# A change to a kernel

A Trainium2 kernel in Tile. Each change is traced through the code before it is run; then its result is given, and at the end why.

## The inputs

From the reference program:

~~~python
kernel_name = 'mk_adj_ffn_d2_adj_256_29ed36'
~~~

The reference program's inputs, by name, type and shape:

~~~text
x: float32 [2708, 256]
adj: int32 [2708, 2708]
L0_gnn_Wq: float32 [256, 256]
L0_gnn_bq: float32 [256]
L0_gnn_Wk: float32 [256, 256]
L0_gnn_bk: float32 [256]
L0_gnn_Wv: float32 [256, 256]
L0_gnn_bv: float32 [256]
L0_ffn_Wr: float32 [256, 8]
L0_ffn_br: float32 [8]
L0_ffn_ln_g: float32 [8, 256]
L0_ffn_ln_b: float32 [8, 256]
L0_ffn_W1: float32 [8, 256, 1024]
L0_ffn_b1: float32 [8, 1024]
L0_ffn_W2: float32 [8, 1024, 256]
L0_ffn_b2: float32 [8, 256]
L1_gnn_W_fc: float32 [256, 256]
L1_gnn_b_fc: float32 [256]
L1_gnn_w_att: float32 [512]
L1_gnn_b_att: float32 []
L1_ffn_gate_w: float32 [256, 8]
L1_ffn_gate_b: float32 [8]
L1_ffn_W1: float32 [8, 256, 512]
L1_ffn_b1: float32 [8, 512]
L1_ffn_W2: float32 [8, 512, 256]
L1_ffn_b2: float32 [8, 256]
~~~

## The kernel

This version passes the check below. Parts that the changes do not touch are left out, as marked.

~~~python
from contextlib import ExitStack
from functools import partial
import concourse.bass as bass
import concourse.tile as tile
from concourse import mybir
from concourse.masks import make_identity
from concourse._compat import with_exitstack
F32 = mybir.dt.float32
I32 = mybir.dt.int32
FP8 = mybir.dt.float8e4
U32 = mybir.dt.uint32
BF16 = mybir.dt.bfloat16
AF = mybir.ActivationFunctionType
ALU = mybir.AluOpType
AX = mybir.AxisListType
PSUM = bass.MemoryType.PSUM
P = 128
N = 2708
D = 256
DC = D // P
E = 8
BN = 512
EPS = 1e-5
NT = (N + P - 1) // P
ROWS = [min(P, N - t * P) for t in range(NT)]
BLOCKS = [
# ... lines 27 to 29 left out
GROUP = 4
BIG = 32768.0
LAG = 2
LAG1 = 3
GROUPS = [6, 6, 4, 3, 3]
FULL_AFTER = {16: 24}
SURE = -(-2 * N // P)
CAP = (NT + 1) * P
SLOTS = (2 * N - E) // P + E
RING = 4
OFTEN = (46, 48)
AHEAD = 3
DROW = D + 2
FAR = 1 << 20
IDLE = E * CAP
@with_exitstack
def adj_ffn_kernel(ctx: ExitStack, tc: tile.TileContext, a: dict, out: bass.AP):
    nc = tc.nc
    const = ctx.enter_context(tc.tile_pool(name="const", bufs=1))
    small = ctx.enter_context(tc.tile_pool(name="small", bufs=4))
    rows = ctx.enter_context(tc.tile_pool(name="rows", bufs=3))
    routing = ctx.enter_context(tc.tile_pool(name="routing", bufs=4))
    dram = ctx.enter_context(tc.tile_pool(name="dram", bufs=1, space=bass.MemoryType.DRAM))
    misc = ctx.enter_context(tc.tile_pool(name="misc", bufs=2, space=PSUM))
    ctx.enter_context(tc.manual_schedule(engines={mybir.EngineType.SP}))
    ident = const.tile([P, P], F32, name="ident")
    make_identity(nc, ident)
    minus_half = const.tile([P, 2], F32, name="minus_half")
    nc.gpsimd.memset(minus_half, -0.5)
    minus_big = const.tile([P, P], BF16, name="minus_big")
    nc.vector.tensor_scalar(minus_big, ident, -BIG, None, ALU.mult)
    ones = const.tile([P, P], BF16, name="ones")
    nc.gpsimd.memset(ones, 1.0)
    before = const.tile([P, P], BF16, name="before")
    nc.gpsimd.affine_select(
        before, ones, pattern=[[1, P]], base=0, channel_multiplier=-1,
        compare_op=ALU.is_gt, fill=0.0,
    )
    once_twice = const.tile([P, 2, 2], F32, name="once_twice")
    for i, value in enumerate((1.0, 1.0 + EPS, EPS, EPS * EPS)):
        nc.gpsimd.memset(once_twice[:, i // 2, i % 2 : i % 2 + 1], value)
    ints = const.tile([P, 1 + E], I32, name="ints")
    part = const.tile([P, 1], F32, name="part")
    nc.gpsimd.iota(ints[:, :1], pattern=[[0, 1]], base=0, channel_multiplier=1)
    nc.vector.tensor_copy(part, ints[:, :1])
    unit = const.tile([P, E], F32, name="unit")
    nc.gpsimd.memset(unit, 1.0)
    expert_ids = const.tile([P, E], F32, name="expert_ids")
    nc.gpsimd.iota(ints[:, 1 : 1 + E], pattern=[[1, E]], base=0, channel_multiplier=0)
    nc.vector.tensor_copy(expert_ids, ints[:, 1 : 1 + E])
    whole_i = const.tile([P, NT + 1], I32, name="whole_i")
    whole = const.tile([P, NT + 1], F32, name="whole")
    nc.gpsimd.iota(whole_i, pattern=[[P, NT + 1]], base=0, channel_multiplier=0)
    nc.vector.tensor_copy(whole, whole_i)
    regions = const.tile([P, E], F32, name="regions")
    nc.vector.tensor_scalar(regions, expert_ids, float(CAP), None, ALU.mult)
    token = const.tile([P, NT], I32, name="token")
    nc.gpsimd.iota(token, pattern=[[P, NT]], base=0, channel_multiplier=1)
    nobody = const.tile([P, DROW], F32, name="nobody")
    nc.vector.memset(nobody, 0.0)
    nobody_i = const.tile([P, 1], I32, name="nobody_i")
    nc.gpsimd.iota(nobody_i, pattern=[[0, 1]], base=N, channel_multiplier=1)
    nc.vector.tensor_copy(nobody.bitcast(I32)[:, D : D + 1], nobody_i)
    def load_bcast(name, n, c0=0):
        t = const.tile([P, n], F32, name=f"{name}_b")
        nc.gpsimd.dma_start(t, a[name][c0 : c0 + n].partition_broadcast(P))
        return t
    bq = const.tile([P, DC], F32, name="bq")
    nc.gpsimd.dma_start(bq, a["L0_gnn_bq"])
    bv_b = load_bcast("L0_gnn_bv", D)
    br_b = load_bcast("L0_ffn_br", E)
    gb_b = load_bcast("L1_ffn_gate_b", E)
    bfc_b = load_bcast("L1_gnn_b_fc", D)
    wdst_b = load_bcast("L1_gnn_w_att", D, D)
    def load_dmajor(pool, name, n, eng=None):
        t = pool.tile([P, DC, n], F32, name=f"{name}_w")
        (eng or nc.sync).dma_start(t, a[name].rearrange("(c p) n -> p c n", p=P))
        return t
    wr = load_dmajor(const, "L0_ffn_Wr", E, nc.gpsimd)
    wg = load_dmajor(const, "L1_ffn_gate_w", E, nc.gpsimd)
    wfc = const.tile([P, DC, D + 1], F32, name="wfc")
    nc.gpsimd.dma_start(wfc[:, :, :D], a["L1_gnn_W_fc"].rearrange("(c p) n -> p c n", p=P))
    for c in range(DC):
        junk = small.tile([P, D], F32, name="junk", bufs=1)
        nc.vector.scalar_tensor_tensor(
            junk, wfc[:, c, :D], 1.0, wdst_b,
            op0=ALU.mult, op1=ALU.mult, accum_out=wfc[:, c, D : D + 1],
        )
    def norm_stats(src, r):
        st = small.tile([P, 6], F32, name="ln_st")
        mv = small.tile([P, 2], F32, name="ln_mv")
        rs = small.tile([P, 2, 2], F32, name="ln_rs")
        nc.vector.bn_stats(st[:r], src)
        nc.vector.bn_aggr(mv[:r], st[:r])
        nc.vector.scalar_tensor_tensor(
            rs[:r, 0], once_twice[:r, 0], mv[:r, 1:2], once_twice[:r, 1],
            op0=ALU.mult, op1=ALU.add,
        )
        nc.gpsimd.tensor_tensor(rs[:r, 1], rs[:r, 0], minus_half[:r], ALU.pow)
        return mv[:r, 0:1], rs[:r, 1, 0:1], rs[:r, 1, 1:2]
    def normed(dst, src, mean, factor):
        nc.vector.tensor_scalar(dst, src, mean, factor, op0=ALU.subtract, op1=ALU.mult)
    def to_columns(dst, src, r):
        tp = misc.tile([P, GROUP, P], F32, name="misc")
        for c in range(DC):
            nc.tensor.transpose(tp[:, c, :r], src[:, c * P : (c + 1) * P], ident[:r, :r])
        nc.scalar.copy(dst, tp[:, :DC, :r])
    def all_sum(pool, sums, w, name):
        spread = pool.tile([P, DC, P], F32, name="spread")
        nc.vector.tensor_copy(spread, sums.unsqueeze(2).to_broadcast([P, DC, P]))
        ps = misc.tile([P, GROUP, P], F32, name="misc").rearrange("p g n -> p (g n)")
        for c in range(DC):
            nc.tensor.matmul(
                ps[:, :D], spread[:, c, :], w[:, c, :D], start=(c == 0), stop=(c == DC - 1)
            )
        total = const.tile([P, D], F32, name=name)
        nc.vector.tensor_copy(total, ps[:, :D])
        return total
    def over_sum(raw, r, total):
        z = small.tile([P, 3], F32, name="z")
        nc.vector.tensor_scalar(z[:r, 0:1], raw[:r, D : D + 1], 0.0, None, ALU.is_equal)
        nc.vector.scalar_tensor_tensor(
            z[:r, 1:2], z[:r, 0:1], float(N), raw[:r, D : D + 1], op0=ALU.mult, op1=ALU.add
        )
        nc.vector.reciprocal(z[:r, 2:3], z[:r, 1:2])
        nc.vector.scalar_tensor_tensor(
            raw[:r, :D], total[:r], z[:r, 0:1], raw[:r, :D], op0=ALU.mult, op1=ALU.add
        )
        return z[:r, 2:3]
    class Line:
        def __init__(self, gap):
            self.gap, self.waiting, self.running, self.since = gap, [], [], gap
        def add(self, steps):
            self.waiting.append(steps)
        def step(self):
            self.since += 1
            if self.waiting and self.since >= self.gap:
                self.running.append(self.waiting.pop(0))
                self.since = 0
            self.running = [s for s in self.running if next(s, self) is not self]
        def busy(self):
            return bool(self.waiting or self.running)
        def finish(self):
            while self.busy():
                self.step()
    def layer0_attention(line):
        with ExitStack() as scope, ExitStack() as until_last:
            last = len(BLOCKS) - 1
            pool = scope.enter_context(tc.tile_pool(name="att0", bufs=1))
            wide = until_last.enter_context(tc.tile_pool(name="wide0", bufs=2, side="right"))
            ps_acc = scope.enter_context(tc.tile_pool(name="acc0", bufs=4, space=PSUM))
            ps_s = scope.enter_context(tc.tile_pool(name="s0", bufs=2, space=PSUM))
            xnT = pool.tile([P, DC, N], F32, name="xnT")
            v = pool.tile([P, NT, D + 1], F32, name="v")
            nc.gpsimd.memset(v[:, :, D : D + 1], 1.0)
            aT = wide.tile([P, DC, D], F32, name="aT", bufs=1)
            cq = wide.tile([P, DC], F32, name="cq", bufs=1)
            def of_block(b, name, shape, dtype, bufs=None):
                if b < last:
                    return wide.tile(shape, dtype, name=name, bufs=bufs)
                return pool.tile(shape, dtype, name=f"{name}_last", bufs=bufs)
            xin = {}
            def load_x(t):
                xin[t] = rows.tile([P, D], F32, name="xin", bufs=9)
                nc.sync.dma_start(xin[t][: ROWS[t]], a["x"][t * P : t * P + ROWS[t], :])
            def load_mask(b, i, into):
                q = N // 4
                for j, t in enumerate(BLOCKS[b][2]):
                    r = ROWS[t]
                    adj = wide.tile([P, q], I32, name="adj", bufs=4)
                    nc.sync.dma_start(
                        adj[:r], a["adj"][t * P : t * P + r, i * q : (i + 1) * q]
                    )
                    nc.vector.tensor_scalar(
                        into[:r, j, i * q : (i + 1) * q], adj[:r], 0, None, ALU.is_le,
                        saturate=False,
                    )
                    yield
            def mask_of(b):
                n = len(BLOCKS[b][2])
                apart = of_block(b, "apart", [P, n, N], FP8)
                for j, t in enumerate(BLOCKS[b][2]):
                    if ROWS[t] < P:
                        nc.gpsimd.memset(apart[:, j, :], 0.0)
                return apart
            def norm(t):
                r, src = ROWS[t], xin.pop(t)
                mean, factor, _ = norm_stats(src[:r], r)
                xn = rows.tile([P, D], F32, name="xn", bufs=4)
                normed(xn[:r], src[:r], mean, factor)
                return xn
            def prepare(t, xn):
                r = ROWS[t]
                to_columns(xnT[:, :, t * P : t * P + r], xn[:r], r)
                ps = misc.tile([P, GROUP, P], F32, name="misc").rearrange("p g n -> p (g n)")
                for c in range(DC):
                    nc.tensor.matmul(
                        ps[:r, :D], xnT[:, c, t * P : t * P + r], wv[:, c, :],
                        start=(c == 0), stop=(c == DC - 1),
                    )
                nc.scalar.copy(v[:r, t, :D], ps[:r, :D])
            with tc.tile_pool(name="fold", bufs=1, side="right") as fold:
                wq = load_dmajor(fold, "L0_gnn_Wq", D)
                wk = load_dmajor(fold, "L0_gnn_Wk", D)
                load_x(0)
                load_x(1)
                wv = load_dmajor(wide, "L0_gnn_Wv", D)
                for t in range(2, 6):
                    load_x(t)
                first = [norm(t) for t in range(4)]
                flat = []
                for w in (wq, wk):
                    f = fold.tile([P, DC, D], F32, name=f"flat{len(flat)}")
                    for o in range(DC):
                        tp = misc.tile([P, GROUP, P], F32, name="misc")
                        for c in range(DC):
                            nc.tensor.transpose(tp[:, c, :], w[:, c, o * P : (o + 1) * P], ident)
                        nc.scalar.copy(f[:, o, :].rearrange("p (c n) -> p c n", c=DC), tp[:, :DC, :])
                    flat.append(f)
                for j in range(DC):
                    ps = ps_s.tile([P, BN], F32, name="s")
# ... lines 251 to 256 left out
                for d in range(DC):
                    ps = ps_s.tile([P, BN], F32, name="s")
# ... lines 259 to 264 left out
            def queries(b):
                b0, nb, _ = BLOCKS[b]
                g = of_block(b, "g", [P, DC, nb], F32)
                for d in range(DC):
                    ps = misc.tile([P, GROUP, P], F32, name="misc").rearrange("p g n -> p (g n)")
                    for c in range(DC):
                        nc.tensor.matmul(
                            ps[:, :nb], aT[:, c, d * P : (d + 1) * P], xnT[:, c, b0 : b0 + nb],
                            start=(c == 0), stop=(c == DC - 1),
                        )
                    nc.scalar.activation(
                        g[:, d, :nb], ps[:, :nb], AF.Identity, bias=cq[:, d : d + 1]
                    )
                return g
            def scores(b, k, g, apart, mT):
                b0, nb, ts_ = BLOCKS[b]
                kr, k0 = ROWS[k], k * P
                ps = ps_s.tile([P, BN], F32, name="s")
# ... lines 283 to 300 left out
            def attend(b, k, p, accs):
                kr = ROWS[k]
                for j, t in enumerate(BLOCKS[b][2]):
                    r = ROWS[t]
                    nc.tensor.matmul(
                        accs[j][:r], p[:kr, j * P : j * P + r], v[:kr, k, :],
                        start=(k == 0), stop=(k == NT - 1),
                    )
            def finish(t, raw, total):
                r, xr = ROWS[t], xin.pop(t)
                rinv = over_sum(raw, r, total)
                nc.vector.scalar_tensor_tensor(
                    raw[:r, :D], raw[:r, :D], rinv, bv_b[:r], op0=ALU.mult, op1=ALU.add
                )
                neg = rows.tile([P, D], F32, name="neg", bufs=2)
                nc.vector.tensor_scalar(neg[:r], raw[:r, :D], 0.0, None, ALU.min)
                nc.scalar.activation(neg[:r], neg[:r], AF.Exp)
                yield
                nc.vector.scalar_tensor_tensor(
                    neg[:r], neg[:r], -1.0, raw[:r, :D], op0=ALU.add, op1=ALU.max
                )
                x1 = rows.tile([P, D], F32, name="x1")
                nc.vector.tensor_add(x1[:r], neg[:r], xr[:r])
                yield from experts0.route(t, x1)
            def evict(b, accs, total):
                for j, t in enumerate(BLOCKS[b][2]):
                    raw = rows.tile([P, D + 1], F32, name="raw", bufs=6)
                    (nc.scalar.copy if j % 2 else nc.vector.tensor_copy)(
                        raw[: ROWS[t]], accs[j][: ROWS[t]]
                    )
                    line.add(finish(t, raw, total))
            apart = mask_of(0)
            for t in range(4):
                prepare(t, first[t])
            for _ in load_mask(0, 0, apart):
                pass
            g = queries(0)
            late, total, accs = [], None, None
            for b, (b0, nb, ts_) in enumerate(BLOCKS):
                mT = of_block(b, "mT", [P, NT, nb], FP8)
                nc.gpsimd.memset(mT[:, NT - 1, :], 0.0)
                later_mask = iter(())
                if b + 1 < len(BLOCKS):
                    apart_next = mask_of(b + 1)
                    later_mask = (x for i in range(4) for x in load_mask(b + 1, i, apart_next))
                for k in range(NT):
                    if b == 0:
                        if k + 6 < NT:
                            load_x(k + 6)
                        if k % 5 == 0 and k < 15:
                            for _ in load_mask(0, k // 5 + 1, apart):
                                pass
                        if k + 4 < NT:
                            prepare(k + 4, norm(k + 4))
                    j = k - (2 if b == last else NT - 1 - GROUP)
                    if 0 <= j < len(ts_):
                        load_x(ts_[j])
                    late.append((b, k, scores(b, k, g, apart, mT)))
                    if len(late) > LAG:
                        b_, k_, p = late.pop(0)
                        if k_ == 0:
                            accs = [
                                ps_acc.tile([P, D + 1], F32, name="acc") for _ in BLOCKS[b_][2]
# ... lines 364 to 367 left out
                    if b == 0 and k == NT - 1:
                        sums = wide.tile([P, DC], F32, name="sums", bufs=1)
# ... lines 370 to 391 left out
    def layer1_attention(mTs, line):
        with ExitStack() as scope:
            pool = scope.enter_context(tc.tile_pool(name="att1", bufs=2))
            ps_acc = scope.enter_context(tc.tile_pool(name="acc1", bufs=6, space=PSUM))
            parts = pool.tile([P, NT, 3, D + 1], BF16, name="parts", bufs=1)
            nc.gpsimd.memset(parts[:, NT - 1], 0.0)
            sums_of = pool.tile([P, DC, NT], F32, name="sums_of", bufs=1)
            x2s = {}
            def load_x2(t):
                x2s[t] = rows.tile([P, D], F32, name="xin", bufs=9)
                nc.sync.dma_start(x2s[t][: ROWS[t]], xd0[t * P : t * P + ROWS[t], :])
            def normed_rows(t):
                r = ROWS[t]
                load_x2(t)
                x2 = x2s.pop(t)
                mean, factor, _ = norm_stats(x2[:r], r)
                xn = rows.tile([P, D], F32, name="xn", bufs=4)
                normed(xn[:r], x2[:r], mean, factor)
                return xn
            def columns(t, xn):
                r = ROWS[t]
                xT = pool.tile([P, DC, P], F32, name="xT")
                to_columns(xT[:, :, :r], xn[:r], r)
                nc.vector.tensor_reduce(sums_of[:, :, t], xT[:, :, :r], AX.X, ALU.add)
                return xT
            def values(t, xT):
                r = ROWS[t]
                ps = misc.tile([P, GROUP, P], F32, name="misc").rearrange("p g n -> p (g n)")
# ... lines 420 to 424 left out
                e = pool.tile([P, D + 1], F32, name="e", bufs=3)
# ... lines 426 to 428 left out
                rest = pool.tile([P, D + 1], F32, name="rest", bufs=3)
# ... lines 430 to 435 left out
            def attend(ts_, k, accs):
                for t, acc in zip(ts_, accs):
                    r, mT, q0 = ROWS[t], mTs[t // GROUP], t % GROUP * P
                    for i in range(3):
                        nc.tensor.matmul(
                            acc[:r], mT[:, k, q0 : q0 + r], parts[:, k, i],
                            start=(k == 0 and i == 0), stop=(k == NT - 1 and i == 2),
                        )
            def finish(t, raw, total):
                r, x2 = ROWS[t], x2s.pop(t)
                rinv = over_sum(raw, r, total)
                yield
                nc.vector.tensor_add(x2[:r], x2[:r], bfc_b[:r])
                x3 = rows.tile([P, D], F32, name="x1")
                nc.vector.scalar_tensor_tensor(
                    x3[:r], raw[:r, :D], rinv, x2[:r], op0=ALU.mult, op1=ALU.add
                )
                yield from experts1.route(t, x3)
            def evict(ts_, accs, total):
                for j, (t, acc) in enumerate(zip(ts_, accs)):
                    raw = rows.tile([P, D + 1], F32, name="raw", bufs=6)
                    (nc.scalar.copy if j % 2 else nc.vector.tensor_copy)(
                        raw[: ROWS[t]], acc[: ROWS[t]]
                    )
                    line.add(finish(t, raw, total))
# ... lines 461 to 463 left out
            for g, wide in enumerate(GROUPS):
                ts_ = list(range(g0, g0 + wide))
                accs = [ps_acc.tile([P, D + 1], F32, name="acc") for _ in ts_]
                line.gap = NT // wide
                for k in range(NT + (LAG1 if g == 0 else 0)):
                    if g == 0:
                        if k + 2 < NT:
                            ahead.append(normed_rows(k + 2))
                        if k < NT:
                            now = cols
# ... lines 474 to 476 left out
                        if k >= LAG1:
                            attend(ts_, k - LAG1, accs)
                    else:
                        attend(ts_, k, accs)
                        line.step()
                    j = k - (NT - 1 - wide if wide > GROUP else NT // 2)
                    if 0 <= j < wide:
                        load_x2(ts_[j])
                    if g > 0:
                        if not experts1.begun and experts1.routed >= experts1.early:
                            experts1.begin()
                if g == 0:
                    sums = pool.tile([P, DC], F32, name="sums", bufs=1)
                    nc.vector.tensor_reduce(sums, sums_of, AX.X, ALU.add)
                    total = all_sum(pool, sums, wfc, "total1")
                evict(ts_, accs, total)
                g0 += wide
    def pack_weights(name, hidden, own_norm):
        hc = hidden // P
        w2 = DC * hidden
        b2 = w2 + hc * D
        b1 = b2 + D
        ln = b1 + hc
        row = ln + (2 * DC if own_norm else 0)
        packed = dram.tile([E * P, row], F32, name=f"{name}_packed")
        def pack(e):
            to = packed[e * P : (e + 1) * P, :]
            nc.sync.dma_start(
                to[:, :w2].rearrange("p (c h) -> p c h", c=DC),
                a[f"{name}_W1"][e].rearrange("(c p) h -> p c h", p=P),
            )
            nc.sync.dma_start(
                to[:, w2:b2].rearrange("p (f d) -> p f d", f=hc),
                a[f"{name}_W2"][e].rearrange("(f p) d -> p f d", p=P),
            )
            nc.sync.dma_start(to[:, b2:b1], a[f"{name}_b2"][e].partition_broadcast(P))
            nc.sync.dma_start(to[:, b1:ln], a[f"{name}_b1"][:, e, :])
            if own_norm:
                with nc.allow_non_contiguous_dma(reason="a few small vectors"):
                    nc.sync.dma_start(to[:, ln : ln + DC], a[f"{name}_ln_g"][:, :, e])
                    nc.sync.dma_start(to[:, ln + DC : row], a[f"{name}_ln_b"][:, :, e])
        background.extend(partial(pack, e) for e in range(E))
        return packed, hc, w2, b2, b1, ln, row
    class Experts:
        def __init__(self, layer, hidden, packed_weights, w_gate, gate_bias, own_norm, xd, disp, early):
            self.hidden, self.packed_weights, self.own_norm = hidden, packed_weights, own_norm
            self.w_gate, self.gate_bias, self.xd, self.disp = w_gate, gate_bias, xd, disp
            self.seen = const.tile([P, E], BF16, name=f"seen{layer}")
            nc.vector.memset(self.seen, 0.0)
            self.routed, self.begun = 0, False
            self.written = []
            self.groups = [f"written{layer}", f"late{layer}", f"apart{layer}", f"after{layer}"]
            self.early = early
            n = FULL_AFTER[early]
            runs = [(0, 0, n // RING), (n, 0, -(-(SURE - n) // RING))]
            self.number = const.tile([P, SLOTS, 2], F32, name=f"number{layer}")
            number_i = const.tile([P, SLOTS], I32, name=f"number_i{layer}")
            for s0, c0, size in runs:
                nc.gpsimd.iota(
                    number_i[:, s0 : s0 + size * RING], pattern=[[1, size], [size, RING]], base=c0,
                    channel_multiplier=0,
                )
            s0 = n + runs[1][2] * RING
            nc.gpsimd.iota(
                number_i[:, s0:], pattern=[[1, SLOTS - s0]], base=s0 - n, channel_multiplier=0
            )
            nc.vector.tensor_copy(self.number[:, :, 0], number_i)
            nc.vector.tensor_scalar(
                self.number[:, :, 1], self.number[:, :, 0], float(P), None, ALU.mult
            )
        def other_rows(self, start, late=True):
            groups = [self.groups[0]] if late else []
            if self.begun:
                groups.append(self.groups[1])
            for group in groups:
                tc.declare_no_dep(start.ins, group=group, reason="other rows of disp")
                tc.add_to_no_dep_group(group, start.ins)
            if late:
                self.written.append(start.ins)
        def beside_early(self, start):
            if self.begun:
                tc.declare_no_dep(start.ins, group=self.groups[2], reason="other rows of xd")
                tc.add_to_no_dep_group(self.groups[3], start.ins)
        def behind_written(self, start):
            for ins in self.written:
                tc.add_manual_dep(
                    start.ins, ins.name,
                    mybir.DependencyInfo(
                        mybir.DependencyClass.Sync, mybir.DependencyReason.DATA
                    ),
                    reason="rows of disp",
                )
            self.written = []
        def route(self, t, x):
            own_norm, xd, disp, seen = self.own_norm, self.xd, self.disp, self.seen
            w_gate, gate_bias = self.w_gate, self.gate_bias
            r = ROWS[t]
            rows2 = [routing.tile([P, DROW], F32, name=f"row{j}") for j in range(2)]
            mean, once, twice = norm_stats(x[:r], r)
            yield
            self.beside_early(nc.sync.dma_start(xd[t * P : t * P + r, :], x[:r]))
            if own_norm:
                xt = rows.tile([P, D], F32, name="xn", bufs=4)[:r]
                normed(xt, x[:r], mean, once)
                normed(rows2[0][:r, :D], x[:r], mean, twice)
            else:
                xt = rows2[0][:r, :D]
                normed(xt, x[:r], mean, once)
            nc.gpsimd.tensor_copy(
                rows2[0].bitcast(I32)[:r, D : D + 1], token[:r, t : t + 1]
            )
            nc.vector.tensor_copy(rows2[1][:r, : D + 1], rows2[0][:r, : D + 1])
            yield
            gT = routing.tile([P, DC, P], F32, name="gT", bufs=2)
            to_columns(gT[:, :, :r], xt, r)
            yield
            ps = misc.tile([P, GROUP, P], F32, name="misc").rearrange("p g n -> p (g n)")
# ... lines 594 to 598 left out
            lg = small.tile([P, E], F32, name="lg")
            nc.vector.tensor_add(lg[:r], ps[:r, :E], gate_bias[:r])
            best = small.tile([P, E], F32, name="best")
            which = small.tile([P, E], U32, name="which")
# ... lines 603 to 605 left out
            p = small.tile([P, E], F32, name="p")
            den = small.tile([P, 2], F32, name="den")
            nc.vector.tensor_scalar(p[:r], best[:r], best[:r, 0:1], None, ALU.subtract)
            nc.scalar.activation(p[:r, :k], p[:r, :k], AF.Exp, accum_out=den[:r, 0:1])
            hot = small.tile([P, 2, E], F32, name="hot")
# ... lines 611 to 614 left out
            sel = small.tile([P, E], BF16, name="sel")
# ... lines 616 to 620 left out
            ps = misc.tile([P, GROUP, P], F32, name="misc").rearrange("p g n -> p (g n)")
# ... lines 622 to 628 left out
            at = small.tile([P, E], F32, name="at")
# ... lines 630 to 634 left out
            to = small.tile([P, 2], I32, name="to")
            with nc.allow_low_precision("whole numbers below 2**24"):
                nc.vector.tensor_reduce(to[:r], hot[:r], AX.X, ALU.add)
            for j in range(2):
                self.other_rows(
                    nc.gpsimd.indirect_dma_start(
                        disp[:], bass.IndirectOffsetOnAxis(ap=to[:r, j : j + 1], axis=0),
                        rows2[j][:r], None,
                    )
                )
            self.routed += 1
        def place(self, s0, s1):
            one, number, disp = self.one, self.number, self.disp
            all_chunks = s0 > 0
            ps = misc.tile([P, GROUP, P], F32, name="misc").rearrange("p g n -> p (g n)")
            nc.tensor.matmul(ps[:, :E], ones, self.seen, start=True, stop=True)
            n_e = one.tile([P, E], F32, name=f"n_e{s0}")
            nc.vector.tensor_copy(n_e, ps[:, :E])
            if all_chunks:
                end = one.tile([P, E], I32, name="end")
                nc.vector.tensor_add(end, n_e, regions)
                for e in range(E):
                    at = nc.values_load(
                        end[0:1, e : e + 1], min_val=e * CAP, max_val=e * CAP + N,
                        engines=(mybir.EngineType.SP,),
                        skip_runtime_bounds_check_because="an expert has at most N tokens",
                    )
                    self.other_rows(nc.sync.dma_start(disp[bass.ds(at, P), :], nobody))
            tab = one.tile([P, NT, E], F32, name="tab")
            nc.vector.tensor_tensor(
                tab, n_e.unsqueeze(1).to_broadcast([P, NT, E]),
                whole[:, 1 - all_chunks : NT + 1 - all_chunks].unsqueeze(2).to_broadcast([P, NT, E]),
                ALU.is_gt if all_chunks else ALU.is_ge,
            )
            chunks = one.tile([P, E], F32, name=f"chunks{s0}")
            nc.vector.tensor_reduce(chunks, tab.rearrange("p t e -> p e t"), AX.X, ALU.add)
            if all_chunks:
                nc.vector.tensor_sub(chunks, chunks, self.taken)
            last = one.tile([P, E], F32, name=f"last{s0}")
            first = one.tile([P, E], F32, name=f"first{s0}")
            nc.vector.tensor_tensor_scan(last, unit, chunks, 0.0, op0=ALU.mult, op1=ALU.add)
            nc.vector.tensor_sub(first, last, chunks)
            offset = one.tile([P, E], F32, name=f"offset{s0}")
            change = one.tile([P, E - 1], F32, name=f"change{s0}")
# ... lines 679 to 685 left out
            passed = one.tile([P, n, E], F32, name=f"passed{s0}")
            nc.vector.tensor_tensor(
                passed, number[:, s0:s1, 0].unsqueeze(2).to_broadcast([P, n, E]),
                last.unsqueeze(1).to_broadcast([P, n, E]), ALU.is_ge,
            )
            nc.vector.tensor_reduce(self.expert[:, s0:s1], passed, AX.X, ALU.add)
            row = one.tile([P, n], F32, name=f"row{s0}")
            if all_chunks:
                some = one.tile([P, n], F32, name="some")
                nc.vector.tensor_scalar(
                    some, passed[:, :, E - 1], -1.0, 1.0, op0=ALU.mult, op1=ALU.add
                )
            nc.vector.tensor_mul(
                passed[:, :, : E - 1], passed[:, :, : E - 1],
                change.unsqueeze(1).to_broadcast([P, n, E - 1]),
            )
            nc.vector.tensor_reduce(row, passed[:, :, : E - 1], AX.X, ALU.add)
            nc.vector.scalar_tensor_tensor(
                row, row, offset[:, 0:1], number[:, s0:s1, 1], op0=ALU.add, op1=ALU.add
            )
            if all_chunks:
                self.used = one.tile([P, 1], I32, name="used")
                nc.vector.tensor_scalar(self.used, last[:, E - 1 : E], float(s0), None, ALU.add)
                nc.vector.scalar_tensor_tensor(
                    row, row, -float(IDLE), some, op0=ALU.add, op1=ALU.mult
                )
                nc.vector.tensor_scalar(
                    self.token_row[:, s0:s1], row, float(IDLE), None, ALU.add
                )
            else:
                nc.vector.tensor_copy(self.token_row[:, s0:s1], row)
                self.taken = one.tile([P, E], F32, name="taken")
                nc.vector.tensor_scalar(last, last, float(n), None, ALU.min)
                nc.vector.tensor_scalar(first, first, float(n), None, ALU.min)
                nc.vector.tensor_sub(self.taken, last, first)
            same = one.tile([P, SLOTS], F32, name=f"same{s0}")
            r0 = max(s0, RING)
            if s0 < RING:
                nc.vector.memset(same[:, :RING], 0.0)
            nc.vector.tensor_tensor(
                same[:, r0:s1], self.expert[:, r0:s1], self.expert[:, r0 - RING : s1 - RING],
                ALU.is_equal,
            )
            weights = one.tile([P, n], F32, name=f"weights{s0}")
            nc.vector.tensor_scalar(
                weights, self.expert[:, s0:s1], float(P), part[:, 0:1], op0=ALU.mult, op1=ALU.add
            )
            nc.vector.scalar_tensor_tensor(
                self.weight_row[:, s0:s1], same[:, s0:s1], float(FAR), weights,
                op0=ALU.mult, op1=ALU.add,
            )
        def begin(self):
            assert self.routed >= self.early
            self.begun = True
            self.scope = ExitStack()
            self.one = self.scope.enter_context(
                tc.tile_pool(name=f"ffn{self.hidden}", bufs=1, side="right")
            )
            self.expert = self.one.tile([P, SLOTS], F32, name="expert")
            self.token_row = self.one.tile([P, SLOTS], I32, name="token_row")
            self.weight_row = self.one.tile([P, SLOTS], I32, name="weight_row")
            self.place(0, FULL_AFTER[self.early])
            row = self.packed_weights[-1]
            self.ring = [self.one.tile([P, row], F32, name=f"ring{i}") for i in range(RING)]
            rows_ = [self.fetch_rows(s) for s in range(AHEAD)]
            self.fetched = [(self.fetch_weights(s), rows_[s]) for s in range(AHEAD)]
        def fetch_weights(self, s):
            w, packed = self.ring[s % RING], self.packed_weights[0]
            nc.gpsimd.indirect_dma_start(
                w, None, packed[:],
                bass.IndirectOffsetOnAxis(ap=self.weight_row[:, s : s + 1], axis=0),
                bounds_check=E * P - 1, oob_is_err=False,
            )
            return w
        def fetch_rows(self, s):
            disp = self.disp
            xg = self.one.tile([P, DROW], F32, name="xg", bufs=RING + 2)
# ... lines 763 to 773 left out
        def run(self, line):
            with (
                self.scope,
                tc.tile_pool(name="ffn2", bufs=2, side="right") as two,
                tc.tile_pool(name="ps_mm", bufs=2, space=PSUM) as ps_mm,
                tc.tile_pool(name="ps_tp", bufs=2, space=PSUM) as ps_tp,
                tc.tile_pool(name="ps_acc", bufs=2, space=PSUM) as ps_acc,
            ):
                self.slots(two, ps_mm, ps_tp, ps_acc, line)
        def slots(self, two, ps_mm, ps_tp, ps_acc, line):
            hidden, own_norm, xd = self.hidden, self.own_norm, self.xd
            _, hc, w2, b2, b1, ln, row = self.packed_weights
            def up(w, xg):
                tp = ps_tp.tile([P, GROUP, P], F32, name="tp")
                for c in range(DC):
                    nc.tensor.transpose(tp[:, c, :], xg[:, c * P : (c + 1) * P], ident)
                xe = two.tile([P, DC, P], F32, name="xe")
# ... lines 791 to 799 left out
                bias2 = two.tile([P, D], F32, name="bias2")
                nc.vector.tensor_copy(bias2, w[:, b2:b1])
                hT = two.tile([P, hc, P], F32, name="hT")
                for g in range(0, hc, GROUP):
                    ps = ps_mm.tile([P, GROUP, P], F32, name="mm")
# ... lines 805 to 819 left out
            def down(s, w, xg, hT, bias2, then):
                ps = ps_acc.tile([P, D], F32, name="acc")
# ... lines 822 to 826 left out
                then()
                y = two.tile([P, D], F32, name="y", bufs=3)
                nc.vector.tensor_add(y, ps, bias2)
                nc.vector.tensor_scalar(y, y, xg[:, D + 1 : D + 2], None, ALU.mult)
                start = nc.gpsimd.indirect_dma_start(
                    xd[:],
                    bass.IndirectOffsetOnAxis(ap=xg.bitcast(I32)[:, D : D + 1], axis=0),
                    y, None, compute_op=ALU.add,
                )
                if s < FULL_AFTER[self.early]:
                    tc.declare_no_dep(start.ins, group=self.groups[3], reason="other rows of xd")
                    tc.add_to_no_dep_group(self.groups[2], start.ins)
            n = FULL_AFTER[self.early]
            line.gap = 1
            placed, behind = False, None
            def slot(s):
                nonlocal placed, behind
                w, xg = self.fetched[s]
                hT, bias2 = up(w, xg)
                line.step()
                def fetch():
                    if s + AHEAD < SLOTS and s + AHEAD == len(self.fetched):
                        self.fetched.append((self.fetch_weights(s + AHEAD), self.fetch_rows(s + AHEAD)))
# ... lines 850 to 859 left out
                if s % 5 == 4 and background:
                    background.pop(0)()
            def in_a_row(s0, s1):
                nonlocal behind
                for s in range(s0, s1):
                    slot(s)
                down(*behind, lambda: None)
                behind = None
            in_a_row(0, OFTEN[0])
            used = nc.values_load(
                self.used[0:1, 0:1], min_val=SURE, max_val=SLOTS,
                skip_runtime_bounds_check_because="a sum of rounded-up parts",
            )
            with tc.If(used > OFTEN[0]):
                in_a_row(OFTEN[0], OFTEN[1])
                with tc.If(used > OFTEN[1]):
                    in_a_row(OFTEN[1], SLOTS)
    background = []
    xd0 = dram.tile([N + P, D], F32, name="xd0")
    xd1 = dram.tile([N + P, D], F32, name="xd1")
    disps = [dram.tile([E * CAP + P, DROW], F32, name=f"disp{i}") for i in range(2)]
    for disp in disps:
        background.append(partial(nc.sync.dma_start, disp[IDLE:, :], nobody))
    packed0 = pack_weights("L0_ffn", 1024, True)
    packed1 = pack_weights("L1_ffn", 512, False)
    experts0 = Experts(0, 1024, packed0, wr, br_b, True, xd0, disps[0], 16)
    experts1 = Experts(1, 512, packed1, wg, gb_b, False, xd1, disps[1], 16)
    for xd in (xd0, xd1):
        background.append(partial(nc.sync.dma_start, xd[N:, :], nobody[:, :D]))
    neighbours = [
        dram.tile([P, NT, nb], FP8, name=f"neighbours{b}") for b, (_, nb, _) in enumerate(BLOCKS)
# ... lines 891 to 893 left out
    with tc.tile_pool(name="mask", bufs=1) as mp:
        mTs = [
            mp.tile([P, NT, nb], FP8, name=f"mT{b}") for b, (_, nb, _) in enumerate(BLOCKS)
        ]
        background.extend(
            partial(nc.sync.dma_start, mTs[b], neighbours[b][:]) for b in range(len(BLOCKS))
        )
# ... lines 901 to 918 left out
def kernel(**inputs):
# ... lines 920 to 923 left out
    for name, v in _laid_out(inputs).items():
        arrays[f"in_{name}_dram"] = v
        aps[name] = nc.dram_tensor(
            f"in_{name}_dram", v.shape, mybir.dt.from_np(v.dtype), kind="ExternalInput"
        ).ap()
    out = nc.dram_tensor("out_0_dram", (N, D), F32, kind="ExternalOutput").ap()
# ... lines 930 to 934 left out
~~~

## The check

Each version is built for the chip and then run in the instruction-level simulator with its race detector on. The run must end, and the outputs must be finite and agree with the reference within bounds. A version can fail by a data race, a semaphore race, a deadlock, NaN or inf, wrong values, a read of memory that it has not written, or a refusal by the build. The simulator fills memory that was never written with NaN and refuses most reads of bytes that still belong to an earlier tile. Tile gives a tile its slot at its first write; tiles of one tag take their slots in the order in which the code first writes them, while other ready work may be reordered; a deadlock over slots is found when the kernel is built. The race detector takes semaphore waits and drains, with what follows from them, as order. Queue order serves between TensorE's matmuls and transposes, except in the row-tile case below; on another engine it does not order a compute instruction's write after an earlier compute instruction's read, whatever the distance. It also counts as data races, when nothing orders them, two engines on one PSUM bank and 32-partition quadrant, reads included; two matmuls from different row tiles of one tiling mode into one bank and quadrant; and two Pool instructions in which different Q7 cores both read or both write the same 16 partitions, the cores being counted from each operand's start partition. A wait on an engine's compute instruction covers its earlier compute instructions. Most reads of SBUF or PSUM bytes last written under another tensor's name are refused, padding included.

## Change 1, to the kernel above

~~~diff
--- before.py
+++ after.py
@@ -31,7 +31,7 @@
 BIG = 32768.0
 LAG = 2
 LAG1 = 3
-GROUPS = [6, 6, 4, 3, 3]
+GROUPS = [6, 6, 5, 3, 2]
 FULL_AFTER = {16: 24}
 SURE = -(-2 * N // P)
 CAP = (NT + 1) * P
@@ -69,9 +69,11 @@
     for i, value in enumerate((1.0, 1.0 + EPS, EPS, EPS * EPS)):
         nc.gpsimd.memset(once_twice[:, i // 2, i % 2 : i % 2 + 1], value)
     ints = const.tile([P, 1 + E], I32, name="ints")
-    part = const.tile([P, 1], F32, name="part")
+    part = const.tile([P, 3], F32, name="part")
     nc.gpsimd.iota(ints[:, :1], pattern=[[0, 1]], base=0, channel_multiplier=1)
-    nc.vector.tensor_copy(part, ints[:, :1])
+    nc.vector.tensor_copy(part[:, 0:1], ints[:, :1])
+    nc.vector.tensor_scalar(part[:, 1:2], part[:, 0:1], -1.0, -float(N), op0=ALU.mult, op1=ALU.add)
+    nc.vector.tensor_scalar(part[:, 2:3], part[:, 0:1], float(N), None, ALU.add)
     unit = const.tile([P, E], F32, name="unit")
     nc.gpsimd.memset(unit, 1.0)
     expert_ids = const.tile([P, E], F32, name="expert_ids")
@@ -90,9 +92,12 @@
     nobody_i = const.tile([P, 1], I32, name="nobody_i")
     nc.gpsimd.iota(nobody_i, pattern=[[0, 1]], base=N, channel_multiplier=1)
     nc.vector.tensor_copy(nobody.bitcast(I32)[:, D : D + 1], nobody_i)
+    constants = []
     def load_bcast(name, n, c0=0):
         t = const.tile([P, n], F32, name=f"{name}_b")
-        nc.gpsimd.dma_start(t, a[name][c0 : c0 + n].partition_broadcast(P))
+        constants.append(
+            partial(nc.gpsimd.dma_start, t, a[name][c0 : c0 + n].partition_broadcast(P))
+        )
         return t
     bq = const.tile([P, DC], F32, name="bq")
     nc.gpsimd.dma_start(bq, a["L0_gnn_bq"])
@@ -101,20 +106,24 @@
     gb_b = load_bcast("L1_ffn_gate_b", E)
     bfc_b = load_bcast("L1_gnn_b_fc", D)
     wdst_b = load_bcast("L1_gnn_w_att", D, D)
-    def load_dmajor(pool, name, n, eng=None):
+    def load_dmajor(pool, name, n):
         t = pool.tile([P, DC, n], F32, name=f"{name}_w")
-        (eng or nc.sync).dma_start(t, a[name].rearrange("(c p) n -> p c n", p=P))
+        nc.sync.dma_start(t, a[name].rearrange("(c p) n -> p c n", p=P))
         return t
-    wr = load_dmajor(const, "L0_ffn_Wr", E, nc.gpsimd)
-    wg = load_dmajor(const, "L1_ffn_gate_w", E, nc.gpsimd)
+    wr = const.tile([P, DC, E], F32, name="wr")
+    wg = const.tile([P, DC, E], F32, name="wg")
     wfc = const.tile([P, DC, D + 1], F32, name="wfc")
-    nc.gpsimd.dma_start(wfc[:, :, :D], a["L1_gnn_W_fc"].rearrange("(c p) n -> p c n", p=P))
-    for c in range(DC):
-        junk = small.tile([P, D], F32, name="junk", bufs=1)
-        nc.vector.scalar_tensor_tensor(
-            junk, wfc[:, c, :D], 1.0, wdst_b,
-            op0=ALU.mult, op1=ALU.mult, accum_out=wfc[:, c, D : D + 1],
+    for to, name in ((wr, "L0_ffn_Wr"), (wg, "L1_ffn_gate_w"), (wfc[:, :, :D], "L1_gnn_W_fc")):
+        constants.append(
+            partial(nc.gpsimd.dma_start, to, a[name].rearrange("(c p) n -> p c n", p=P))
         )
+    def dst_column():
+        for c in range(DC):
+            junk = small.tile([P, D], F32, name="junk", bufs=1)
+            nc.vector.scalar_tensor_tensor(
+                junk, wfc[:, c, :D], 1.0, wdst_b,
+                op0=ALU.mult, op1=ALU.mult, accum_out=wfc[:, c, D : D + 1],
+            )
     def norm_stats(src, r):
         st = small.tile([P, 6], F32, name="ln_st")
         mv = small.tile([P, 2], F32, name="ln_mv")
@@ -236,7 +245,16 @@
                 wv = load_dmajor(wide, "L0_gnn_Wv", D)
                 for t in range(2, 6):
                     load_x(t)
-                first = [norm(t) for t in range(4)]
+                with tc.manual_schedule(
+                    engines={mybir.EngineType.DVE, mybir.EngineType.Pool}
+                ):
+                    first = [norm(t) for t in range(4)]
+                    for start in constants:
+                        start()
+                    apart = mask_of(0)
+                    for _ in load_mask(0, 0, apart):
+                        pass
+                dst_column()
                 flat = []
                 for w in (wq, wk):
                     f = fold.tile([P, DC, D], F32, name=f"flat{len(flat)}")
@@ -329,11 +347,8 @@
                         raw[: ROWS[t]], accs[j][: ROWS[t]]
                     )
                     line.add(finish(t, raw, total))
-            apart = mask_of(0)
             for t in range(4):
                 prepare(t, first[t])
-            for _ in load_mask(0, 0, apart):
-                pass
             g = queries(0)
             late, total, accs = [], None, None
             for b, (b0, nb, ts_) in enumerate(BLOCKS):
@@ -479,7 +494,7 @@
                     else:
                         attend(ts_, k, accs)
                         line.step()
-                    j = k - (NT - 1 - wide if wide > GROUP else NT // 2)
+                    j = k - (NT - 1 - wide if wide > GROUP + 1 else NT // 2)
                     if 0 <= j < wide:
                         load_x2(ts_[j])
                     if g > 0:
@@ -528,15 +543,16 @@
             self.groups = [f"written{layer}", f"late{layer}", f"apart{layer}", f"after{layer}"]
             self.early = early
             n = FULL_AFTER[early]
-            runs = [(0, 0, n // RING), (n, 0, -(-(SURE - n) // RING))]
+            size = -(-(SURE - n) // RING)
+            runs = [(0, 0, n // RING, 1), (n, size - 1, size, -1)]
             self.number = const.tile([P, SLOTS, 2], F32, name=f"number{layer}")
             number_i = const.tile([P, SLOTS], I32, name=f"number_i{layer}")
-            for s0, c0, size in runs:
+            for s0, c0, size, step in runs:
                 nc.gpsimd.iota(
-                    number_i[:, s0 : s0 + size * RING], pattern=[[1, size], [size, RING]], base=c0,
-                    channel_multiplier=0,
-                )
-            s0 = n + runs[1][2] * RING
+                    number_i[:, s0 : s0 + size * RING], pattern=[[step, size], [size, RING]],
+                    base=c0, channel_multiplier=0,
+                )
+            s0 = n + size * RING
             nc.gpsimd.iota(
                 number_i[:, s0:], pattern=[[1, SLOTS - s0]], base=s0 - n, channel_multiplier=0
             )
@@ -650,16 +666,6 @@
             nc.tensor.matmul(ps[:, :E], ones, self.seen, start=True, stop=True)
             n_e = one.tile([P, E], F32, name=f"n_e{s0}")
             nc.vector.tensor_copy(n_e, ps[:, :E])
-            if all_chunks:
-                end = one.tile([P, E], I32, name="end")
-                nc.vector.tensor_add(end, n_e, regions)
-                for e in range(E):
-                    at = nc.values_load(
-                        end[0:1, e : e + 1], min_val=e * CAP, max_val=e * CAP + N,
-                        engines=(mybir.EngineType.SP,),
-                        skip_runtime_bounds_check_because="an expert has at most N tokens",
-                    )
-                    self.other_rows(nc.sync.dma_start(disp[bass.ds(at, P), :], nobody))
             tab = one.tile([P, NT, E], F32, name="tab")
             nc.vector.tensor_tensor(
                 tab, n_e.unsqueeze(1).to_broadcast([P, NT, E]),
@@ -695,6 +701,19 @@
                 nc.vector.tensor_scalar(
                     some, passed[:, :, E - 1], -1.0, 1.0, op0=ALU.mult, op1=ALU.add
                 )
+            if all_chunks:
+                end = one.tile([P, E], F32, name="end")
+                change_end = one.tile([P, E - 1], F32, name="change_end")
+                passed_end = one.tile([P, n, E], F32, name="passed_end")
+                nc.vector.tensor_add(end, n_e, regions)
+                nc.vector.tensor_sub(change_end, end[:, 1:], end[:, : E - 1])
+                nc.vector.tensor_mul(
+                    passed_end[:, :, : E - 1], passed[:, :, : E - 1],
+                    change_end.unsqueeze(1).to_broadcast([P, n, E - 1]),
+                )
+                nc.vector.tensor_copy(
+                    passed_end[:, :, E - 1 :], end[:, 0:1].unsqueeze(1).to_broadcast([P, n, 1])
+                )
             nc.vector.tensor_mul(
                 passed[:, :, : E - 1], passed[:, :, : E - 1],
                 change.unsqueeze(1).to_broadcast([P, n, E - 1]),
@@ -706,6 +725,7 @@
             if all_chunks:
                 self.used = one.tile([P, 1], I32, name="used")
                 nc.vector.tensor_scalar(self.used, last[:, E - 1 : E], float(s0), None, ALU.add)
+                self.mark_rows(s0, passed_end, row)
                 nc.vector.scalar_tensor_tensor(
                     row, row, -float(IDLE), some, op0=ALU.add, op1=ALU.mult
                 )
@@ -733,6 +753,19 @@
             nc.vector.scalar_tensor_tensor(
                 self.weight_row[:, s0:s1], same[:, s0:s1], float(FAR), weights,
                 op0=ALU.mult, op1=ALU.add,
+            )
+        def mark_rows(self, s0, ends, row):
+            n = SLOTS - s0
+            left = self.one.tile([P, n], F32, name="left")
+            self.has = self.one.tile([P, n], I32, name="has")
+            self.instead = self.one.tile([P, n, 2], I32, name="instead")
+            nc.vector.tensor_reduce(left, ends, AX.X, ALU.add)
+            nc.vector.tensor_sub(left, left, row)
+            nc.vector.tensor_scalar(left, left, part[:, 0:1], None, ALU.is_gt)
+            nc.vector.tensor_scalar(self.has, left, -1.0, None, ALU.mult)
+            nc.vector.memset(self.instead, 0)
+            nc.vector.tensor_scalar(
+                self.instead[:, :, 0], left, part[:, 1:2], part[:, 2:3], op0=ALU.mult, op1=ALU.add
             )
         def begin(self):
             assert self.routed >= self.early
@@ -827,10 +860,19 @@
                 then()
                 y = two.tile([P, D], F32, name="y", bufs=3)
                 nc.vector.tensor_add(y, ps, bias2)
-                nc.vector.tensor_scalar(y, y, xg[:, D + 1 : D + 2], None, ALU.mult)
+                to = xg.bitcast(I32)[:, D : D + 2]
+                if s >= FULL_AFTER[self.early]:
+                    i = s - FULL_AFTER[self.early]
+                    to = two.tile([P, 2], I32, name="to", bufs=3)
+                    nc.vector.tensor_tensor(
+                        to, xg.bitcast(I32)[:, D : D + 2],
+                        self.has[:, i : i + 1].to_broadcast([P, 2]), ALU.bitwise_and,
+                    )
+                    nc.vector.tensor_tensor(to, to, self.instead[:, i], ALU.bitwise_or)
+                nc.vector.tensor_scalar(y, y, to.bitcast(F32)[:, 1:2], None, ALU.mult)
                 start = nc.gpsimd.indirect_dma_start(
                     xd[:],
-                    bass.IndirectOffsetOnAxis(ap=xg.bitcast(I32)[:, D : D + 1], axis=0),
+                    bass.IndirectOffsetOnAxis(ap=to[:, 0:1], axis=0),
                     y, None, compute_op=ALU.add,
                 )
                 if s < FULL_AFTER[self.early]:
~~~

### Trace

1. The diff, hunk by hunk.
- `GROUPS` becomes [6, 6, 5, 3, 2]. This touches tag `acc` (6 bufs), `xin` (9), `raw` (6) and `line.gap`.
- `part` grows to [P, 3], with columns p, -p-N and p+N.
- `load_bcast`, `wr`, `wg` and `wfc` get their Pool DMAs through the list `constants`. The `wfc` column D moves into `dst_column`.
- The first norms, the constants, `mask_of(0)` and the first `load_mask` sit in a manual order for DVE and Pool inside `fold`. The old mask lines are removed.
- The `load_x2` threshold becomes `GROUP + 1`.
- `number` runs downwards within each ring lane from slot 24.
- `place` loses the register loads and the eight `disp[bass.ds(at, P), :]` writes.
- `place` gains `end` (F32), `change_end` and `passed_end`.
- `mark_rows` is new and writes `left`, `has` and `instead`.
- `down` masks columns D and D+1 into `to` for s >= 24.

2. Groups. The sum is 6+6+5+3+2 = 22 = NT. `acc` needs at most 6 banks, and 6 + 2 of `misc` = 8. For g = 2 the gap is 22 // 5 = 4, so group 1's finishers start near k = 0, 4, 8, 12, 16, 20, and each last reads its `x2` one step later. Group 2's loads come at k = 11 to 15. At k = 11 about three old tiles live, and by k = 15 at most 3 + 5 = 8 of 9. In g = 3 the gap is 7 and four of five start; the fifth starts near k = 10 of g = 4. Live `raw` after the last evict is about 2 + 2 = 4 of 6. `routed` reaches 16 early in g = 4, so `begin` is still reached. Slots close.

3. Constants. Does a reader come before its writer? Every entry of `constants` is started before `dst_column()`, whose reads of `wfc[:, c, :D]` and `wdst_b` follow in program order. `bv_b`, `br_b`, `gb_b`, `bfc_b`, `wr` and `wg` are read only in finish and route code, later still. `bq` was not deferred. The writes go to the same tiles that these readers read, so Tile's dependency tracking covers them.

4. Manual block. SP order is wq, wk, x0, x1, wv, x2 to x5, then the adj loads. If block 0 holds four row tiles (the `BLOCKS` lines are left out), that is four `adj` tiles in 4 bufs. The four `xn` tiles fill exactly 4 bufs, and their reader `prepare` comes after `flat`, whose operands depend on none of these slots. DVE's norm waits for Pool's `pow`, which precedes the constants on Pool. No cycle appears.

5. Numbers. SURE = ceil(5416/128) = 43, so size = ceil(19/4) = 5. Element 4i+j gets 4 - i + 5j: slot 24 gets 4, slot 27 gets 19, slot 40 gets 0 and slot 43 gets 15. The set is 0..19 once each. The tail starts at 44 with 20..25, and SLOTS = 42 + 8 = 50. If number 19 is idle, slot 27 has expert 8, row 1024 + p exceeds the bounds check 1023, and the ring keeps its old weights. Slot 31 then differs from expert 8 and fetches anew. This closes.

6. `mark_rows`. `passed_end` is taken before `passed` is multiplied in place. The sum over E gives end[0] plus the changes passed, hence the end of that slot's expert. `left = end - row`, then `left > p` is 1 for a real row. `has` is -1 or 0, and `instead` is 0 or p + N. For an idle slot `row` is at or past the end of expert 7, so has = 0 and the target is N + p, matching `nobody_i`. Lines 679-685, which define `offset`, are left out. `token_row` of an idle slot is IDLE without p, which fits a chunk start. The DVE operands are SBUF and int32 for the bitwise operations, which the Trainium skill's DVE scalar-operands page describes as exact on raw bits. `passed_end` costs 26*8*4 = 832 bytes, a small growth.

7. The removed block. Who now writes `disp` past each expert's last row? Formerly P rows of `nobody` from `end` covered any partial chunk, because a chunk extends at most 127 rows past the end. The remaining writers are `indirect_dma_start(disp[:], ... to[:r, j : j + 1] ...)` in `route`, which place real tokens, and `disp[IDLE:, :]` with `nobody`, at 8*CAP. Neither reaches region e between n_e and the next multiple of 128.

8. Example: with n_e = 677 the expert has six chunks, five full. The sixth starts at row 640 of the region, holds 37 tokens and leaves 91 rows never written. `tab` with `is_gt` counts ceil, so this chunk is numbered and gets an ordinary `token_row`. `fetch_rows` is partly left out (763 to 773) and unchanged. The tile it fills is a full `xg` [P, DROW], and `transpose(tp[:, c, :], xg[:, c*P:(c+1)*P], ident)` reads all 128 rows. Unless every n_e is a multiple of 128, unwritten bytes are read; 5416 = 42*128 + 40, so at least one expert has a remainder on any input.

9. Does the mask close this? It acts in `down` on columns D and D+1 only, after `up` has used columns 0..D-1. For a missing row the gate is 0, but y is NaN, and NaN * 0 is NaN. That row is added into `xd[N + p]`, outside the N rows the layers read. So the harm may stay out of the final rows if the transposes and matmuls keep tokens apart, as the per-token columns suggest. The check nevertheless counts a read of memory that was never written, and NaN on the way, as failures. The first 24 slots are safe: 16 tiles give 4096 rows, at least 32 - 8 = 24 full chunks.

10. Order after the removal. `written` still collects the routing writes through `other_rows`. The register loads on SP went with their DMAs, and nothing else printed used them. No new race appears.

11. Weighing. Slots, order, numbering and bit masks hold. The fault certain on every schedule is the read of `disp` rows past an expert's end, whose only writer was removed; NaN in `up` and in the masked rows follows from it. The forecast is a failure on never-written memory, with the NaN report as the near alternative. Some chance of passing remains if only the final rows are judged.

Verdict before the run: it reads memory that it has not written, or goes out of bounds (chance of passing: 30 in 100).

### Result

The version produced NaN or inf.

~~~text
NonfiniteError: disp0_128 has 19092 nan elements, 57.8125%
~~~

## Trying a fix

Steps 7 and 8 found this. The 57.8125% of disp0_128 is 74 of 128 rows, and 74 rows of DROW = 258 make the 19092 elements: a chunk with 54 tokens. Eight scatters of `nobody` from each `end` supply those rows without register loads.

~~~diff
--- before.py
+++ after.py
@@ -707,4 +707,13 @@
                 passed_end = one.tile([P, n, E], F32, name="passed_end")
                 nc.vector.tensor_add(end, n_e, regions)
+                spare = one.tile([P, E], I32, name="spare")
+                nc.vector.tensor_scalar(spare, end, part[:, 0:1], None, ALU.add)
+                for e in range(E):
+                    self.other_rows(
+                        nc.gpsimd.indirect_dma_start(
+                            disp[:], bass.IndirectOffsetOnAxis(ap=spare[:, e : e + 1], axis=0),
+                            nobody, None,
+                        )
+                    )
                 nc.vector.tensor_sub(change_end, end[:, 1:], end[:, : E - 1])
                 nc.vector.tensor_mul(
~~~

Rows `end` to `end + 127` cover every partial chunk and stay in their region, since 2708 + 127 is below CAP = 2944. `other_rows` puts the scatters under the same groups and the same `written` list as the routing scatters, so late fetches should wait. New risks are 32 more bytes per partition for `spare`, and the treatment of a whole-tensor scatter beside early fetches. Both look small; a second hidden fault in the change weighs more. Chance of passing: 80 in 100.

The patched version passed the check.

The pass confirms that the rows past each `end` were what was missing, in both layers, since both go through `place`; it was not run on a chip. The patch cures the fault. It gives back eight padding writes, now on Pool, though the register loads stay gone. With them the masks in `down` look redundant. That late fetches wait for the scatters rests on left-out lines, which the forecast hedges with "should".

## Why change 1 failed

The deciding rule comes from the check: memory that was never written holds NaN, and a DMA that reads such rows of an F32 DRAM tile, as with `disp` here, fails the version. A later mask cannot help, because `self.has` and `self.instead` alter only columns D and D+1 in `down`, after the gather. Before the change, the SP writes of `nobody` from each expert's end protected these rows.

Chip harm is unclear. DRAM would hold arbitrary bytes, and masked rows go to `xd[N + p]`, outside the N real rows; whether a NaN row stays apart in the fp32 `transpose` was not tested.

The trace in hindsight. The forecast was not right in its class: it named a read of never-written memory, and the check reported NaN. The cause was right, and the patched version bears it out. Steps 7 and 8 decided it, and step 9 foresaw the NaN, though step 11 ranked that report second.

Step 2 is false at "four of five start". With gap 7 and the last start at k = 20 of g = 2, starts fall at k = 5, 12, 19, so three. "The fifth starts near k = 10" is false too: with gap 11 the fourth starts at k = 8 and the fifth at k = 19. Hence `raw` is 3 + 2 = 5 of 6, not "2 + 2 = 4". The slots still fit. "`routed` reaches 16 early in g = 4" falls with them: groups 0 and 1 give 12 and g = 3 starts three more, so the sixteenth tile starts at k = 8 of g = 4. Its printed yields put its count at k = 12 or later. The patched version ran to its end, so `begin` was reached; whether in this loop or in a left-out line, the printed code does not show.

Steps 4, 6 and 8 leaned on left-out lines. The failing result settles the doubt in step 9 whether masking suffices for the check; it does not.

To carry over. When a change replaces padding writes with a later mask, check that every padded row a gather still reads has some writer, because a mask on index and gate columns acts only after the gather has read the data.
